# A change to a kernel

A Trainium2 kernel in raw Bass. Each change is traced through the code before it is run; then its result is given, and at the end why.

## The inputs

From the reference program:

~~~python
kernel_name = 'mk_flamingo_gated_d4_seqx_r8_2cd954'
~~~

The reference program's inputs, by name, type and shape:

~~~text
x: float32 [32, 64, 256]
ctx_2048: float32 [32, 64, 256]
mask_BxS2_bk0: bool [32, 64]
g_xattn: float32 [4]
g_ffn: float32 [4]
L0_ffn_gate_w: float32 [8, 256]
L0_ffn_w1: float32 [8, 256, 176]
L0_ffn_w3: float32 [8, 256, 176]
L0_ffn_w2: float32 [8, 176, 256]
L0_ffn_sw1: float32 [256, 352]
L0_ffn_sw3: float32 [256, 352]
L0_ffn_sw2: float32 [352, 256]
L1_xattn_Wq: float32 [256, 256]
L1_xattn_Wg: float32 [256, 256]
L1_xattn_bg: float32 [256]
L1_xattn_Wkv: float32 [512, 256]
L1_xattn_Wo: float32 [256, 256]
L1_ffn_router_w: float32 [8, 256]
L1_ffn_gate_w: float32 [8, 512, 256]
L1_ffn_up_w: float32 [8, 512, 256]
L1_ffn_down_w: float32 [8, 256, 512]
L2_xattn_Wq: float32 [256, 256]
L2_xattn_Wk: float32 [64, 256]
L2_xattn_Wv: float32 [64, 256]
L2_xattn_Wfc: float32 [256, 256]
L2_xattn_bfc: float32 [256]
L2_ffn_W1: float32 [7, 256, 256]
L2_ffn_Wg: float32 [7, 256, 256]
L2_ffn_W2: float32 [7, 256, 256]
L2_ffn_Ws1: float32 [256, 256]
L2_ffn_Wsg: float32 [256, 256]
L2_ffn_Ws2: float32 [256, 256]
L2_ffn_gate_w: float32 [256, 7]
L2_ffn_gate_b: float32 [7]
L2_ffn_biases: float32 [7]
L3_xattn_decay: float32 []
L3_xattn_W_in: float32 [256, 256]
L3_xattn_b_in: float32 [256]
L3_xattn_W_out: float32 [256, 256]
L3_xattn_b_out: float32 [256]
L3_xattn_gamma: float32 [256]
L3_xattn_beta: float32 [256]
L3_ffn_w1: float32 [1024, 256]
L3_ffn_w2: float32 [256, 1024]
~~~

## The kernel

This version passes the check below. Parts that the changes do not touch are left out, as marked.

~~~python
from contextlib import ExitStack
import numpy as np
import concourse.bass as bass
from concourse import mybir
ACT = mybir.ActivationFunctionType
ALU = mybir.AluOpType
AX = mybir.AxisListType
F32 = mybir.dt.float32
F32R = mybir.dt.float32r
BF16 = mybir.dt.bfloat16
F16 = mybir.dt.float16
I32 = mybir.dt.int32
# ... lines 13 to 15 left out
P = 128
D = 256
DC = D // P
BATCH, SEQ = 32, 64
TOK = BATCH * SEQ
TILES = TOK // P
BT = 4
BLK = BT * P
BLOCKS = TILES // BT
# ... lines 25 to 29 left out
RAW = 4096
# ... lines 31 to 40 left out
def build_program(nc, io):
    ctx = ExitStack()
    with ctx:
        def sb(name, shape, dt=F32):
            return ctx.enter_context(nc.sbuf_tensor(name, shape, dt))
        def sem(name):
            return ctx.enter_context(nc.semaphore(name))
        def sems(prefix, names):
            return [sem(prefix + "_" + name) for name in names.split()]
        X = sb("resid", [P, TILES, D])
# ... lines 51 to 62 left out
        xhi_at = nc.sbuf_base
        xhi = sb("xhi", [P, DC, TOK], F32R)
        xlo = sb("xlo", [P, DC, TOK], F32R)
        ctx_in_at = nc.sbuf_base
# ... lines 67 to 71 left out
        raw = sb("raw", [P, RAW])
# ... lines 73 to 80 left out
        bank = [ctx.enter_context(nc.psum_tensor(f"bank{i}", [P, 512], F32)) for i in range(8)]
        def over(name, base, at, shape, dt=F32):
            return nc.alloc_sbuf_tensor_at(name, shape, dt, offset=base + 4 * at)
# ... lines 84 to 105 left out
        def block_of(dram, i):
            v = dram.rearrange("b s d -> (b s) d").rearrange("(i k p) d -> i p k d", k=BT, p=P)
            return v[ds(i, 1)].rearrange("o p k d -> p (o k) d")
        passed = sem("passed")
        class Phase:
            def __init__(self, prefix, count):
                self.all = [sem(f"{prefix}_{i}") for i in range(count)]
# ... lines 113 to 122 left out
        def linker(eng, s, base=0):
            count = [0]
            def link(ins):
                ins.then_inc(s, 1)
                count[0] += 1
                eng.wait_ge(s, base + count[0])
# ... lines 129 to 131 left out
        weight.loaded, weight.turned, weight.ready = sems("weight", "loaded turned ready")
        weight_counts = [(0, 0, 0)]
        def count_weights(loaded, turned, ready):
            was = Names()
# ... lines 136 to 142 stand in the diff
        def setup_sync(sp):
            sp.dma_start(gates[:, 0:4], io["g_xattn"].partition_broadcast(P)).then_inc(small_loaded, 16)
# ... lines 145 to 151 stand in the diff
        def setup_gpsimd(pool):
# ... lines 153 to 157 left out
            pool.affine_select(out=ident[:, :], in_=ident[:, :], compare_op=ALU.not_equal, fill=1.0, base=0,
# ... lines 159 to 161 left out
        def setup_scalar(act):
            act.wait_ge(small_loaded, 48)
            act.activation(gates[:, :], gates[:, :], ACT.Tanh).then_inc(gates_set, 1)
        def setup_vector(dve):
            dve.memset(raw[:, :], 0.0).then_inc(gated_sems[2], 1)
        def setup_tensor(pe):
            pe.wait_ge(ident_set, 2)
        norm_sems = sems("norm", "stat rstd xn tp hi lo")
# ... lines 170 to 237 left out
        def make_scan():
# ... lines 239 to 243 left out
            def sync(sp):
                sp.dma_start(decay, io["L3_xattn_decay"].partition_broadcast(P)).then_inc(scan.loaded, 16)
            def gpsimd(pool):
                pool.memset(of_row, 0.0).then_inc(scan.masks, 1)
                for h in range(2):
                    pool.wait_ge(scan.masks, 1 + h)
                    pool.affine_select(out=of_row, in_=of_row, compare_op=ALU.not_equal, fill=1.0,
                                       base=1 - SEQ * (h + 1), pattern=[[1, SEQ]], channel_multiplier=1).then_inc(scan.masks, 1)
# ... lines 252 to 284 left out
        ctx_here = sems("ctx_here", "0 1 2 3")
# ... lines 286 to 292 left out
        def layer0_attention(before, done):
# ... lines 294 to 309 left out
            def sync(sp):
                for i in range(BLOCKS):
                    if i:
                        x_sync(sp, i)
                    sp.dma_start(context[:, i * BT:(i + 1) * BT, :], block_of(io["ctx_2048"], i)).then_inc(s.ctx[i], 16)
                    if i == 0:
                        mask_sync(sp)
                layer0_lead.sync(sp)
# ... lines 318 to 355 left out
            def vector_norm(dve, t, k):
                if not isinstance(t, int) or t >= RING:
                    hold(dve, s.in_ps, t - RING + 1)
# ... lines 359 to 365 stand in the diff
                        t = i * BT + k
                        dve.wait_ge(norm.stat, i * 2 * BT + BT)
                        dve.bn_aggr(ln_mv[:, t, :], ln_stat[:, t, :]).then_inc(norm.stat, 1)
                def masks():
                    dve.wait_ge(small_loaded, 48)
# ... lines 371 to 459 left out
            def sync(sp):
                if w_rows:
                    sp.dma_start(w_in[0:E, :], dram_w).then_inc(r.loaded, 16)
                else:
                    for c in range(DC):
                        sp.dma_start(w_in[:, c, :], dram_w[c * P:(c + 1) * P, :]).then_inc(r.loaded, 16)
                if dram_b is not None:
                    sp.dma_start(bias_in[:, 0, :], dram_b.partition_broadcast(P)).then_inc(r.loaded, 16)
                if dram_bias is not None:
                    sp.dma_start(bias_in[:, 1, :], dram_bias.partition_broadcast(P)).then_inc(r.loaded, 16)
# ... lines 470 to 520 left out
        whole_sems = sems("whole", "raw size total chain ternary tern shifted w_tp w up relu once prod peak pair rate turned "
                            "wholeT down acc")
        tern_raw = sems("tern_raw", "0 1 2")
        def make_ternary():
            w = Names()
            E, I = 8, 512
# ... lines 527 to 533 left out
            raw_m = [over(f"tern_raw{r}", work_at, at, [P, 3, MAT]) for r, at in enumerate(w.slot_at)]
# ... lines 535 to 545 left out
            def sync(sp, i, matrices=range(3)):
                for m in matrices:
                    name = ("L1_ffn_gate_w", "L1_ffn_up_w", "L1_ffn_down_w")[m]
                    src = io[name][expert(i)].rearrange("(a p) k -> p a k", p=P)
                    to = raw_m[slot_of[i]][:, m, :].rearrange("p (a k) -> p a k", k=I if m == 2 else D)
                    sp.dma_start(to, src).then_inc(tern_raw[slot_of[i]], 16)
# ... lines 552 to 564 left out
            def vector_scale(dve, i, to=bank[7]):
                n = expert(i)
                dve.wait_ge(total, i + 1)
                dve.tensor_scalar(w.mean[:, :, n], total_at(i, to), 1.0 / (I * D), QUANT_EPS, ALU.mult, ALU.max).then_inc(chain, 1)
# ... lines 569 to 620 left out
        ternary = make_ternary()
# ... lines 622 to 629 stand in the diff
        row1 = sb("row1", [P, 1])
# ... lines 631 to 637 stand in the diff
            def take(*shape, dt=F32):
# ... lines 639 to 651 left out
        def make_sorter(E, K, NT, EACH, use, gate, router, small, lay, p, rows, columns, biased, everywhere=False):
# ... lines 653 to 672 left out
            whole = [which.stop, NT, E]
# ... lines 674 to 803 left out
            return o
# ... lines 805 to 811 stand in the diff
                    sp.wait_ge(s.acc[K - 1], b - BACK_SLOTS)
# ... lines 813 to 844 left out
        def clear_gpsimd(pool, g):
            pool.memset(clear_row[:, :], 0.0).then_inc(made, 1)
            pool.memset(clear_place[:, :, :], 0.0).then_inc(made, 1)
            pool.iota(clear_int[:, 0:g.NT], [[P, g.NT]], base=g.K * TOK, channel_multiplier=1).then_inc(made, 1)
# ... lines 849 to 854 left out
            pool.iota(count_int[:, :], [[1, P]], base=0, channel_multiplier=0).then_inc(made, 1)
            pool.iota(row_int[:, :], [[0, 1]], base=1, channel_multiplier=1).then_inc(made, 1)
# ... lines 857 to 864 left out
        def sorted_experts(name, sublayer, split, turn, gate, before, done, g, experts, top, inner, shared_inner, router_args, at,
                           load_shared, load_routed, steps_at, beside):
            E, K, I, SI, NT = experts, top, inner, shared_inner, g.NT
            KR = I // DC
            EACH = DC * 2 * I + DC * D
            DOWN_AT = DC * 2 * I
# ... lines 871 to 876 left out
            LINES = len(lines)
            p = Names()
            (
                p.kept0, p.kept1, p.raw, p.hi0, p.lo0, p.stage0, p.stage1, p.stage2, p.hi, p.lo_late, p.lo, p.shift,
                p.up1, p.up2, p.silu, p.hid, p.ahi, p.alo, p.down, p.acc,
                p.ones, p.mask, p.ranks, p.chain, p.paid, p.where, p.which, p.lined, p.rows0, p.rows1, p.rows2, p.rows3
            ) = late.of("kept0 kept1 raw hi0 lo0 stage0 stage1 stage2 hi lo_late lo shift up1 up2 silu hid ahi alo down acc "
# ... lines 884 to 887 left out
            (
                s.here0, s.here1, s.here2, s.here3, s.in_ps, s.hi, s.lo, s.up, s.silu, s.act, s.turn_ps, s.ahi, s.alo, s.down, s.out,
                s.back0, s.back1, s.back2, s.back3, s.stat, s.acc
# ... lines 891 to 898 stand in the diff
            def gone_up_to(j):
                return was_gone[j % OUT_RING] + 16 * (j // OUT_RING + 1)
# ... lines 901 to 917 left out
            y_out = over(name + "_y", xhi_at, 3072, [P, OUT_RING, D])
# ... lines 919 to 943 left out
            LOW_PARTS, SCATTERED, LATE_AT = 4, 4, (7, 9)
            HIGH_BEHIND, LOW_BEHIND = {0: 3, 1: 4, 2: 5, 6: 6, 8: 7}, {1: 3, 2: 4, 3: 5, 7: 6, 9: 7}
            ORDER = tuple((n + E - STAGES) % E for n in range(E))
# ... lines 947 to 960 left out
            def up_w(w, mat, c, q):
                base = (mat * DC + c) * SI + chunks[q][0]
                return w[:, base:base + chunks[q][1]]
            def down_w(w, q):
                base = 2 * DC * SI + q * D
# ... lines 966 to 980 left out
            def early_scalar(act, x):
                if x < SHARED_PARTS:
                    act.wait_ge(p.raw, 16 * load_shared.count)
# ... lines 984 to 988 left out
            def sync(sp):
                def keep(i):
                    sp.wait_ge(norm.xn, (norm.first + i) * BT + BT)
                    sp.dma_start(g.tokens.rearrange("(i k p) d -> i p k d", k=BT, p=P)[i], through[i % 2][:, :, :]).then_inc(p.kept[i % 2], 16)
                for i in range(BLOCKS):
                    keep(i)
                for n in range(STAGES, 2 * STAGES):
                    sp.wait_ge(p.lo, (n - STAGES + 1) * LOW_PARTS)
                    routed(sp, n)
                for i in range(2):
                    sp.wait_ge(p.kept[i], 16 * 2)
                sp.wait_ge(norm.tp, (norm.first_tp + BLOCKS) * DC)
                for t in range(TILES):
                    if t >= LINES:
                        sp.wait_ge(sent[t % LINES], sent_up_to(t - LINES))
                    if t in LATE_AT:
                        n = 2 * STAGES + LATE_AT.index(t)
                        sp.wait_ge(p.lo_late, n - 2 * STAGES + 1)
                        routed(sp, n)
                    rows = g.tokens[t * P:(t + 1) * P, :].unsqueeze(1).to_broadcast([P, K, D])
                    sp.dma_start(lines[t % LINES][:, :, 0:D], rows).then_inc(p.rows[t % LINES], 16)
                for t in range(TILES - LINES, TILES):
                    sp.wait_ge(sent[t % LINES], sent_up_to(t))
                for j in range(NT):
                    if j >= AHEAD_IN:
                        sp.wait_ge(s.here[j % AHEAD_IN], 16 * (j // AHEAD_IN))
                    if j >= IN_RING:
                        sp.wait_ge(s.lo, j - IN_RING + 1)
                        sp.wait_ge(s.out, j - IN_RING + 1)
                    sp.dma_start(got[:, j % IN_RING, :], g.sorted[j * P:(j + 1) * P, :]).then_inc(s.here[j % AHEAD_IN], 16)
                    beside.sync(sp, j, s)
                for j in range(NT - OUT_RING, NT):
                    sp.wait_ge(gone[j % OUT_RING], gone_up_to(j))
                beside.bias_sync(sp)
                rows = g.outputs[0:K * TOK, :].rearrange("(k c q p) d -> c k p q d", k=K, q=2, p=P)
                for x, (a, b) in enumerate(BACK_PAIRS):
                    if x == len(BACK_PAIRS) - 2:
                        beside.context_sync(sp)
                    if x == len(BACK_PAIRS) - 1:
                        beside.behind_sync(sp)
                    for c in range(a, b):
                        for k in range(K):
                            sp.dma_start(y_back[:, (c + PAIRS // 2) % PAIRS, k], rows[c, k]).then_inc(s.back[x], 16)
# ... lines 1032 to 1037 stand in the diff
                    norm.gpsimd_rstd(pool, i)
                pool.iota(row_int, [[TOK, K], [P, TILES]], base=0, channel_multiplier=1).then_inc(p.ones, 1)
                pool.iota(at_int, [[P, NT]], base=0, channel_multiplier=0).then_inc(p.ones, 1)
                pool.iota(rank_int, [[-1, E]], base=E, channel_multiplier=0).then_inc(p.ones, 1)
# ... lines 1042 to 1048 left out
                for n in range(STAGES):
                    e = ORDER[n]
                    pool.wait_ge(p.hi, HIGH_PARTS * (n + 1))
                    for h in range(LOW_PARTS):
                        here = slice(e * EACH + h * EACH // LOW_PARTS, e * EACH + (h + 1) * EACH // LOW_PARTS)
                        pool.tensor_tensor(rlo[:, here], staging[:, n % STAGES, h * EACH // LOW_PARTS:(h + 1) * EACH // LOW_PARTS],
                                           rhi[:, here].bitcast(F32), ALU.subtract).then_inc(p.lo, 1)
# ... lines 1056 to 1058 left out
                def payload(t):
                    if t >= LINES:
                        pool.wait_ge(sent[t % LINES], sent_up_to(t - LINES))
                    pool.tensor_copy(lines[t % LINES][:, :, D:ROW], pay[:, t, :, :]).then_inc(p.lined, 1)
# ... lines 1063 to 1065 left out
                for t in range(TILES):
                    if t + 1 < TILES:
                        payload(t + 1)
                    if t and t % SCATTERED == 0:
                        pool.wait_ge(sent[(t - 1) % LINES], sent_up_to(t - 1))
                    pool.wait_ge(p.lined, t + 1)
                    pool.wait_ge(p.rows[t % LINES], 16 * (t // LINES + 1))
                    for k in range(K):
                        pool.indirect_dma_start(g.sorted, bass.IndirectOffsetOnAxis(ap=index[:, k, t:t + 1], axis=0),
                                                lines[t % LINES][:, k, :], None).then_inc(sent[t % LINES], 16)
                for j in range(NT):
                    pool.wait_ge(s.lo, j + 1)
                    if j == 0:
                        pool.sem_clear(late.range)
                    pool.wait_ge(s.out, j + 1)
                    pool.indirect_dma_start(g.outputs, bass.IndirectOffsetOnAxis(ap=dest[:, j:j + 1], axis=0),
                                            y_out[:, j % OUT_RING, :], None).then_inc(gone[j % OUT_RING], 16)
# ... lines 1083 to 1196 left out
            def vector_low_weights(dve, n):
                here = slice(ORDER[n] * EACH, (ORDER[n] + 1) * EACH)
# ... lines 1199 to 1387 left out
        def layer0_experts(before, done):
            EXPERTS, SHARED = 8, 2 * L0_I
            left = SHARED - 2 * P
            def load_shared(sp, to, signal):
                up = to[:, 0:2 * DC * SHARED].rearrange("p (m c i) -> p m c i", m=2, c=DC)
# ... lines 1393 to 1399 left out
            def load_routed(sp, e, to, signal):
                up = to[:, 0:DC * 2 * L0_I].rearrange("p (c m i) -> p c m i", c=DC, m=2)
# ... lines 1402 to 1475 left out
            def sync(sp):
                for t in range(RING - 1, TILES):
                    if t >= RING:
                        load_context(sp, (t,))
                    if t == RING - 1:
                        sp.wait_ge(weight.turned, was.turned + 4)
                        ternary.sync(sp, 6)
                    if t == RING + 4:
                        sp.wait_ge(ternary.tern_there, 5 * ternary.PER)
                        ternary.sync(sp, 7)
                sp.wait_ge(norm.rstd, norm.all_there)
# ... lines 1487 to 1681 left out
        quant_sems = sems("quant", "chain scale shifted tp turned")
# ... lines 1683 to 1721 left out
        def layer1_experts(before, done):
            E, K, I = 8, 2, 512
            IC = I // P
            NT = K * TILES + E - 1
            MAT, EACH = ternary.MAT, 3 * ternary.MAT
            ROW = D // 2 + 1
            GATE, UP, DOWN = 0, 1, 2
# ... lines 1729 to 1738 left out
            (
                s.raw, s.size, s.total, s.chain, s.gate, s.tern, s.shifted, s.w_tp, s.w, s.up, s.relu, s.once,
# ... lines 1741 to 1755 stand in the diff
            scratch = over("f1_scratch", work_at, 5072, [P, 3376])
            rows = [over(f"f1_rows{k}", work_at, 8448 + k * TILES * P // 2, [P, TILES, P], F16)[:, :, :] for k in range(K)]
            xT = over("f1_xT", xhi_at, 0, [P, 2, DC, BLK])
            rounded = over("f1_rounded", xhi_at, 2048, [P, 2, BT, D])
            row_out = over("f1_row_out", xhi_at, 4096, [P, 2, BT, ROW])
            columns = [over(f"f1_columns{k}", xhi_at, 5136 + k * TILES * NT, [P, TILES, 2, NT], F16)[:, :, :, :] for k in range(K)]
            xq = over("f1_xq", xhi_at, 0, [P, 2, DC, P], BF16)
            relu = over("f1_relu", xhi_at, 256, [P, 2, I])
            once = over("f1_once", xhi_at, 1280, [P, 2, I])
            prod = over("f1_prod", xhi_at, 2304, [P, 4, I])
            shifted = over("f1_shifted", xhi_at, 4352, [P, 2, I])
            wholeT = over("f1_wholeT", xhi_at, 5376, [P, 2, I], BF16)
            y_out = over("f1_y", xhi_at, 5888, [P, OUT_RING, D])
# ... lines 1769 to 1787 left out
            def sync(sp):
                router.sync(sp)
                for i in range(BLOCKS):
                    sp.wait_ge(p.rowed, i + 1)
                    sp.dma_start(tokens.rearrange("(i k p) d -> i p k d", k=BT, p=P)[i], row_out[:, i % 2, :, :]).then_inc(p.kept[i % 2], 16)
                layer2_early.sync(sp)
                sync_combine(sp, K, NT, outputs, y_back, s, gone_up_to)
            def gpsimd(pool):
                pool.wait_ge(*before)
                pool.sem_clear(late.range)
# ... lines 1798 to 1802 left out
                def gather(j):
                    if j >= FLIGHT:
                        pool.wait_ge(sent[j % FLIGHT], sent_up_to(j - FLIGHT))
                    pool.indirect_dma_start(got[:, j, :], None, tokens,
                                            bass.IndirectOffsetOnAxis(ap=sorter.token[:, j:j + 1], axis=0)).then_inc(sent[j % FLIGHT], 16)
                for j in range(LEAD):
                    if j >= FIRST_ROWS:
                        pool.wait_ge(s.up, j - FIRST_ROWS + 1)
                    gather(j)
# ... lines 1812 to 1818 stand in the diff
                act.wait_ge(p.shift, i + 1)
# ... lines 1820 to 1835 left out
            def scalar_in(act, j):
                act.wait_ge(s.in_ps, j + 1)
                if j >= 2:
                    act.wait_ge(s.up, j - 1)
# ... lines 1840 to 1855 left out
            def scalar_out(act, j):
# ... lines 1857 to 1863 stand in the diff
                for i in range(BLOCKS + 2):
# ... lines 1865 to 1927 left out
            def vector_quad(dve, link, j):
                four = slice(j, min(j + QUAD, NT))
                for x in range(four.start, four.stop):
                    dve.wait_ge(sent[x % FLIGHT], sent_up_to(x))
# ... lines 1932 to 1935 left out
            def vector_tile(dve, link, j):
                dve.wait_ge(s.relu, j + 1)
                dve.wait_ge(s.up, j + 1)
# ... lines 1939 to 2078 left out
        def layer2_attention(before, done):
# ... lines 2080 to 2115 left out
            raw = over("a2_raw", work_at, ternary.slot_at[0], [P, 9 * D])
# ... lines 2117 to 2142 left out
                tiles = io["ctx_2048"].rearrange("b s d -> (b s) d").rearrange("(t p) d -> t p d", p=P)
# ... lines 2144 to 2154 left out
            def sync(sp):
                tiles = io["ctx_2048"].rearrange("b s d -> (b s) d").rearrange("(t p) d -> t p d", p=P)
                layer2_weights.sync_first(sp)
                for i in range(1, TILES // RING):
                    for k in range(RING):
                        sp.wait_ge(s.ctx_ps, (i - 1) * (RING // PT) + k // PT + 1)
                        sp.dma_start(ctx_in[:, k, :], tiles[i * RING + k]).then_inc(ctx_here[k], 16)
                layer2_weights.sync_late(sp)
                for x in range(2):
                    layer2_entry.tokens(sp, x)
                sp.wait_ge(s.score, UNITS // PAIRS)
                layer2_entry.sync(sp)
                layer2_entry.tokens(sp, 2)
                sp.wait_ge(norm.rstd, norm.all_there)
# ... lines 2169 to 2480 left out
        def layer2_experts(before, done):
            E, K, I = 7, 3, 256
            IC = I // P
            NT = K * TILES + E - 1
            UP_COLS, DOWN_AT = 2 * I, DC * 2 * I
            EACH = DOWN_AT + IC * D
# ... lines 2487 to 2489 left out
            PIECE = EACH // PIECES
            GATHERS = 8
            GATE = gates[:, 6:7]
# ... lines 2493 to 2495 left out
            (
                p.raw, p.raw_late, _, p.shared, p.hi, p.lo, p.hi0, p.lo0, p.kept0, p.kept1, p.shift,
                p.mask, p.ranks, p.chain, p.which
            ) = gated_sems
            p.inverse, p.slots = sems("f2", "inverse slots")
            (
                p.up1, p.up2, p.silu, p.hid, p.down, p.hot, p.copied, p.added,
                s.in_ps, s.hi, s.lo, s.up, s.silu, s.act, s.turn_ps, s.ahi, s.alo, s.down, s.out,
                s.back0, s.back1, s.back2, s.back3, s.acc0, s.acc1, s.acc2
            ) = early.of("up1 up2 silu hid down hot copied added "
# ... lines 2506 to 2517 stand in the diff
            raw_s = over("f2_raw_shared", work_at, 3072, [P, EACH])
# ... lines 2519 to 2525 left out
            rows = [over(f"f2_rows{k}", base, at, [P, TILES, P], F16)[:, :, :] for k, (base, at) in enumerate(((xn_at, 0), (ctx_sb_at, 0), (work_at, 9504)))]
            columns = [over("f2_columns0", work_at, hot_at, [P, TILES, 2, NT], F16)[:, :, :, :],
                       over("f2_columns1", ctx_in_at, 0, [P, TILES, 2, NT], F16)[:, :, :, :],
# ... lines 2529 to 2531 left out
            xT_hi = over("f2_xT_hi", xhi_at, 0, [P, 2, DC, P], F32R)
            xT_lo = over("f2_xT_lo", xhi_at, 512, [P, 2, DC, P], F32R)
            silu = over("f2_silu", xhi_at, 1024, [P, 2, I])
            act32 = over("f2_act", xhi_at, 1536, [P, 2, I])
            aT_hi = over("f2_aT_hi", xhi_at, 2048, [P, 2, IC, P], F32R)
            aT_lo = over("f2_aT_lo", xhi_at, 2560, [P, 2, IC, P], F32R)
            y_out = over("f2_y", xhi_at, 3072, [P, OUT_RING, D])
            small, lay = taker(over("f2_places", mask_at, 0, [P, 392]), 392), taker(scratch, SCRATCH)
            router = make_router("f2", 2, taker(over("f2_logits", work_at, hot_at + TILES * NT, [P, 728]), 728), E, False, io["L2_ffn_gate_w"], io["L2_ffn_gate_b"], io["L2_ffn_biases"])
            norm = make_norm(5, split=1, turn=2)
            sorter = make_sorter(E, K, NT, EACH, 2, GATE, router, small, lay, p, rows, columns, True)
            shift = ln_ve
            through = (xn, ctx_sb)
            def load(sp, up_gate_down, to, signal):
                up = to[:, 0:DOWN_AT].rearrange("p (c m i) -> p c m i", c=DC, m=2)
                for mat in range(2):
                    sp.dma_start(up[:, :, mat, :], up_gate_down[mat].rearrange("(c p) i -> p c i", p=P)).then_inc(signal, 16)
# ... lines 2549 to 2560 left out
            def gpsimd_weights(pool, e):
                if e < STAGES:
                    pool.wait_ge(p.raw, STAGES * LOADS)
                else:
                    pool.wait_ge(p.raw_late, (E - STAGES) * LOADS)
                for h in range(PIECES):
                    here, there = slice(e * EACH + h * PIECE, e * EACH + (h + 1) * PIECE), slice(h * PIECE, (h + 1) * PIECE)
                    pool.tensor_copy(rhi[:, here], staging[:, e % STAGES, there]).then_inc(p.hi, 1)
                for h in range(PIECES):
                    here, there = slice(e * EACH + h * PIECE, e * EACH + (h + 1) * PIECE), slice(h * PIECE, (h + 1) * PIECE)
                    pool.wait_ge(p.hi, e * PIECES + h + 1)
                    pool.tensor_tensor(rlo[:, here], staging[:, e % STAGES, there], rhi[:, here].bitcast(F32), ALU.subtract).then_inc(p.lo, 1)
# ... lines 2573 to 2589 left out
            summary_context = over("f2_summary_context", xhi_at, DC * TOK, [P, TILES, D])
            POOLED, POOLED_T, TURNED, STATE, RESULT = bank[0], bank[1], bank[2:4], bank[4], bank[5]
            def load_weights(sp):
                sp.dma_start(raw_in, io["L3_xattn_W_in"].rearrange("(a p) k -> p a k", p=P)).then_inc(weight.loaded, 16)
                sp.dma_start(raw_out, io["L3_xattn_W_out"].rearrange("(a p) k -> p a k", p=P)).then_inc(weight.loaded, 16)
# ... lines 2595 to 2603 stand in the diff
                act.activation(flat(w_out), TURNED[1][:, :], ACT.Copy).then_inc(weight.ready, 1)
                act.wait_ge(m.given, 1)
                act.activation(pooled_rows, POOLED[0:BATCH, 0:D], ACT.Copy).then_inc(m.kept, 1)
# ... lines 2607 to 2612 left out
            def tensor_summary(pe):
                pe.wait_ge(weight.loaded, was_m.loaded + 16 * 4 + 16 * 2)
                for j, w in enumerate((raw_in, raw_out)):
                    for c in range(DC):
                        for a in range(DC):
                            tp = pe.transpose(TURNED[j][:, c * D + a * P:c * D + (a + 1) * P], w[:, a, c * P:(c + 1) * P], ident[:, :])
                tp.then_inc(weight.turned, 1)
# ... lines 2620 to 2626 stand in the diff
                                       start=b == 0, stop=b == BATCH - 2)
                mm.then_inc(m.given, 1)
# ... lines 2629 to 2705 left out
            layer2_entry.means, layer2_entry.deviations, layer2_entry.shift, layer2_entry.tokens = entry_means, entry_deviations, entry_shift, sync_tokens
# ... lines 2707 to 2713 stand in the diff
                load_context(sp)
                sync_combine(sp, K, NT, outputs, y_back, s, gone_up_to)
            def gpsimd(pool):
                pool.wait_ge(*before)
                pool.sem_clear(late.range)
# ... lines 2719 to 2725 left out
                def gather(j):
                    if j >= FLIGHT:
                        pool.wait_ge(sent[j % FLIGHT], sent_up_to(j - FLIGHT))
                    if j >= GATHERS:
                        pool.wait_ge(s.in_ps, j - GATHERS + 1)
                    pool.indirect_dma_start(got[:, j % GATHERS, :], None, tokens,
                                            bass.IndirectOffsetOnAxis(ap=sorter.token[:, j:j + 1], axis=0)).then_inc(sent[j % FLIGHT], 16)
                for j in range(GATHERS):
                    gather(j)
# ... lines 2735 to 2741 stand in the diff
                act.wait_ge(s.in_ps, j + 1)
                if j >= 2:
                    act.wait_ge(s.up, j - 1)
                act.activation(xT_hi[:, j % 2].rearrange("p c n -> p (c n)"), bank[j % 2][:, 0:DC * P], ACT.Copy).then_inc(s.hi, 1)
            def scalar(act):
# ... lines 2747 to 2772 left out
                for j in range(NT + 2):
                    if j < NT:
                        act.wait_ge(s.up, j + 1)
                        if j >= 2:
                            act.wait_ge(s.act, j - 1)
                        act.activation(silu[:, j % 2, :], bank[2 + j % 2][:, 0:I], ACT.Silu).then_inc(s.silu, 1)
# ... lines 2779 to 2786 left out
                    if j >= 2:
# ... lines 2788 to 2794 stand in the diff
                scalar_summary(act)
            CONTEXT_AT = 20
            SHARES_AT, SIZES_AT, SIGNS_AT = 12, (16, 18), tuple(range(26, 42, 2))
# ... lines 2798 to 2807 left out
            room = over("f2_whole_y", xhi_at, DC * TOK, [P, DC, TOK])
# ... lines 2809 to 2814 left out
            def vector_shared(dve, b, h):
                dve.wait_ge(p.copied, 2 * b + h + 1)
                at = flat(X[:, b * BT + 2 * h:b * BT + 2 * h + 2, :])
                dve.tensor_tensor(at, at, whole_y(b, h), ALU.add).then_inc(p.added, 1)
            def vector(dve):
# ... lines 2820 to 2846 left out
                for j in range(NT + 1):
                    if j < NT:
# ... lines 2849 to 2851 left out
                        dve.tensor_tensor(act32[:, j % 2, :], silu[:, j % 2, :], bank[2 + j % 2][:, I:2 * I], ALU.mult).then_inc(s.act, 1)
# ... lines 2853 to 2865 left out
                dve.wait_ge(p.added, 2 * BLOCKS)
# ... lines 2867 to 2896 left out
            def tensor(pe):
# ... lines 2898 to 2928 left out
                for j in range(NT + 2):
                    if j < NT:
# ... lines 2931 to 2939 left out
                        mm.then_inc(s.up, 1)
# ... lines 2941 to 2968 left out
        def make_whole_weights():
            w = Names()
            I = 1024
            IC = I // P
            MAT = I * D // P
            UP, DOWN = 0, 1
# ... lines 2975 to 2977 left out
            w.up, w.down = lay(DC, I, dt=BF16), lay(IC, D, dt=BF16)
# ... lines 2979 to 2985 left out
            whole = Names()
            (
                whole.raw, whole.size, whole.total, whole.chain, _, whole.tern, _, whole.w_tp, whole.w
            ) = whole_sems[0:9]
# ... lines 2990 to 2999 stand in the diff
                act.activation(tern[:, m, :], raw_m[:, m, :], ACT.Abs, accum_out=size_sum[:, m:m + 1]).then_inc(whole.size, 1)
            def sync_sizes(sp):
                sp.wait_ge(whole.size, was.size + 2)
                sp.dma_start(sizes, size_sum).then_inc(whole.raw, 16)
                sp.wait_ge(whole.raw, was.raw + 48)
                sp.dma_start(all_sums, sizes.rearrange("q m -> (q m)").partition_broadcast(P)).then_inc(whole.total, 16)
            links = []
            def vector_means(dve):
                dve.wait_ge(whole.total, was.total + 16)
                links.append(linker(dve, whole.chain, was.chain))
                link = links[0]
                link(dve.tensor_reduce(w.mean, all_sums.rearrange("p (q m) -> p m q", m=2), AX.X, ALU.add))
                link(dve.tensor_scalar(w.mean, w.mean, 1.0 / (I * D), QUANT_EPS, ALU.mult, ALU.max))
                link(dve.reciprocal(per_mean, w.mean))
                link(dve.tensor_scalar(w.out_factor, w.mean[:, DOWN:DOWN + 1], gates[:, 7:8], None, ALU.mult))
            def vector_op(m, op):
                def step(dve):
# ... lines 3017 to 3021 left out
                    else:
                        dve.tensor_scalar(tern[:, m, :], tern[:, m, :], 1.0, None, ALU.min).then_inc(whole.tern, 1)
                return step
            w.vector_steps = [vector_means] + [vector_op(m, op) for m in range(2) for op in range(3)]
            def tensor_turn(pe):
                for q in range(4):
                    m, half = divmod(q, 2)
                    pe.wait_ge(whole.tern, was.tern + m + 1)
# ... lines 3030 to 3032 left out
                    tp.then_inc(whole.w_tp, 1)
            def scalar_keep(act):
                for q in range(4):
                    act.wait_ge(whole.w_tp, was.w_tp + q + 1)
                    to = w.up[:, q, :] if q < 2 else flat(w.down[:, q % 2 * IC // 2:(q % 2 + 1) * IC // 2, :])
                    act.activation(to, bank[q][:, :].bitcast(BF16), ACT.Copy).then_inc(whole.w, 1)
            w.turned_from, w.w_sems, w.tern_there, w.w_there = tern, whole, was.tern + 2, was.w + 4
# ... lines 3040 to 3043 left out
        def layer3_attention(before, done):
            whole_weights.made = make_whole_weights()
            whole = whole_weights.made
# ... lines 3047 to 3051 left out
            assert lay.at <= whole.free, lay.at
            lay.at = whole.free
            lay.at = whole.free + 3 * TILES * P
# ... lines 3055 to 3063 left out
                s.masks, s.spread, s.normed, s.set, s.stat, s.rstd, s.affine, s.offset, s.scaled
# ... lines 3065 to 3071 stand in the diff
                dve.wait_ge(weight.loaded, was.loaded + 16 * 2)
# ... lines 3073 to 3078 stand in the diff
            def gpsimd(pool):
                pool.memset(spread, 0.0).then_inc(s.masks, 1)
                pool.wait_ge(s.masks, 1)
                at = spread.rearrange("r k (h t) -> r k h t", h=2)
                pool.affine_select(out=at, in_=at, compare_op=ALU.not_equal, fill=1.0, base=0,
# ... lines 3084 to 3176 left out
        def layer3_experts(before, done):
            I = 1024
            IC = I // P
            HALF = I // 2
            UP = 0
# ... lines 3182 to 3199 left out
            def sync(sp):
                with sp.Fori(0, BLOCKS) as i:
                    sp.wait_ge(s.acc, was.acc + i * BT + BT)
                    sp.dma_start(block_of(io["out"], i), X[:, ds(i * BT, BT), :]).then_inc(stored, 16)
                sp.wait_ge(stored, 16 * BLOCKS)
# ... lines 3205 to 3386 left out
    arrays, io = {}, {}
# ... lines 3388 to 3392 left out
        io[name] = nc.dram_tensor("in_" + name, a.shape, mybir.dt.from_np(a.dtype), kind="ExternalInput").ap()
# ... lines 3394 to 3396 left out
~~~

## The check

Each version is built for the chip and then run in the instruction-level simulator with its race detector on. The run must end, and the outputs must be finite and agree with the reference within bounds. A version can fail by a data race, a semaphore race, a deadlock, NaN or inf, wrong values, a read of memory that it has not written, or a refusal by the build. The simulator fills memory that was never written with NaN and refuses most reads of bytes that still belong to an earlier tile. The race detector takes semaphore waits and drains, with what follows from them, as order. Queue order serves between TensorE's matmuls and transposes, except in the row-tile case below; on another engine it does not order a compute instruction's write after an earlier compute instruction's read, whatever the distance. It also counts as data races, when nothing orders them, two engines on one PSUM bank and 32-partition quadrant, reads included; two matmuls from different row tiles of one tiling mode into one bank and quadrant; and two Pool instructions in which different Q7 cores both read or both write the same 16 partitions, the cores being counted from each operand's start partition. A wait on an engine's compute instruction covers its earlier compute instructions. Most reads of SBUF or PSUM bytes last written under another tensor's name are refused, padding included.

## Change 1, to the kernel above

~~~diff
--- before.py
+++ after.py
@@ -136,7 +136,7 @@
             was.loaded, was.turned, was.ready = weight_counts[-1]
             weight_counts.append((was.loaded + loaded, was.turned + turned, was.ready + ready))
             return was
-        x_loaded, small_loaded = sems("x_loaded", "0 1 2 3"), sem("small_loaded")
+        landed, small_loaded = sems("landed", "0 1 2 3"), sem("small_loaded")
         mask_at = nc.sbuf_base
         mask_in = sb("mask_in", [P, TILES, P], U8)
         const_set, gates_set, ident_set = sem("const_set"), sem("gates_set"), sem("ident_set")
@@ -145,7 +145,7 @@
             sp.dma_start(gates[:, 4:8], io["g_ffn"].partition_broadcast(P)).then_inc(small_loaded, 16)
             x_sync(sp, 0)
         def x_sync(sp, i):
-            sp.dma_start(X[:, BT * i:BT * i + BT, :], block_of(io["x"], i)).then_inc(x_loaded[i], 16)
+            sp.dma_start(X[:, BT * i:BT * i + BT, :], block_of(io["x"], i)).then_inc(landed[i], 16)
         def mask_sync(sp):
             sp.dma_start(mask_in[:, :, :].rearrange("p t k -> p (t k)"),
                          io["mask_BxS2_bk0"].rearrange("b s -> (b s)").partition_broadcast(P)).then_inc(small_loaded, 16)
@@ -359,7 +359,7 @@
                 norm.vector_tile(dve, t, k, xn[:, k, :])
             def vector(dve):
                 def stats(i):
-                    dve.wait_ge(x_loaded[i], 16)
+                    dve.wait_ge(landed[i], 16)
                     for t in range(i * BT, (i + 1) * BT):
                         next_stat(dve, t)
                     for k in range(BT):
@@ -622,8 +622,8 @@
         layer3_lead = Names()
         layer1_weights = Names()
         made, cleared = sem("made"), sem("cleared")
-        sent, gone = sems("sent", "0 1 2 3"), sems("gone", "0 1 2 3")
-        scattered = [(0,) * 8]
+        sent, gone = sems("sent", "0 1 2 3"), sems("gone", "0 1 2 3") + landed
+        scattered = [(0,) * 12]
         tri = sb("tri", [P, P], F16)
         all_one = sb("all_one", [P, P], F16)
         counting = sb("counting", [P, P], F16)
@@ -631,7 +631,7 @@
         count_int = over("count_int", xhi_at, 512, [P, P], I32)
         row_int = over("row_int", xhi_at, 640, [P, 1], I32)
         FLIGHT, TABLES = 4, 10
-        IN_RING, OUT_RING, AHEAD_IN = 7, 4, 4
+        IN_RING, OUT_RING, AHEAD_IN = 7, 8, 4
         ROW = D + 2
         def taker(area, size):
             used_up = [0]
@@ -805,7 +805,7 @@
         BACK_SLOTS, BACK = 12, ((0, 2), (2, 5), (5, 8), (8, 12), (12, 16))
         def sync_combine(sp, K, NT, outputs, y_back, s, moved_up_to):
             for j in range(NT - OUT_RING, NT):
-                sp.wait_ge(gone[j % FLIGHT], moved_up_to(j))
+                sp.wait_ge(gone[j % OUT_RING], moved_up_to(j))
             back = outputs[0:K * TOK, :].rearrange("(k t p) d -> k p t d", k=K, p=P)
             for c, (a, b) in enumerate(BACK):
                 if b > BACK_SLOTS:
@@ -891,8 +891,8 @@
             ) = early.of("here0 here1 here2 here3 in_ps hi lo up silu act turn_ps ahi alo down out "
                          "back0 back1 back2 back3 stat acc")
             s.here, s.back = (s.here0, s.here1, s.here2, s.here3), (s.back0, s.back1, s.back2, s.back3)
-            was_sent, was_gone = scattered[-1][0:4], scattered[-1][4:]
-            scattered.append(tuple(was_sent[r] + 16 * K * len(range(r, TILES, LINES)) * (r < LINES) for r in range(4))
+            was_sent, was_gone = scattered[-1][0:FLIGHT], scattered[-1][FLIGHT:]
+            scattered.append(tuple(was_sent[r] + 16 * K * len(range(r, TILES, LINES)) * (r < LINES) for r in range(FLIGHT))
                              + tuple(was_gone[r] + 16 * len(range(r, NT, OUT_RING)) for r in range(OUT_RING)))
             def sent_up_to(t):
                 return was_sent[t % LINES] + 16 * K * (t // LINES + 1)
@@ -1032,6 +1032,7 @@
             def gpsimd(pool):
                 pool.wait_ge(*before)
                 pool.sem_clear(early.range)
+                pool.sem_clear(range(landed[0].num, landed[-1].num + 1))
                 router.gpsimd(pool)
                 for i in range(BLOCKS):
                     pool.wait_ge(norm.stat, sublayer * 2 * TILES + (i + 1) * 2 * BT)
@@ -1741,15 +1742,16 @@
                 s.prod, s.peak, s.pair, s.rate, s.turned, s.wholeT, s.down, s.acc1
             ) = whole_sems
             s.back, s.acc = (s.back0, s.back1, s.back2, s.back3), (s.acc0, s.acc1)
-            was_sent, was_gone = scattered[-1][0:4], scattered[-1][4:]
-            scattered.append(tuple(was[r] + 16 * len(range(r, NT, FLIGHT)) for was in (was_sent, was_gone) for r in range(FLIGHT)))
+            was_sent, was_gone = scattered[-1][0:FLIGHT], scattered[-1][FLIGHT:]
+            scattered.append(tuple(was_sent[r] + 16 * len(range(r, NT, FLIGHT)) for r in range(FLIGHT))
+                             + tuple(was_gone[r] + 16 * len(range(r, NT, OUT_RING)) for r in range(OUT_RING)))
             PAIRS = (NT + 1) // 2
             QUAD = 4
             chain0 = ternary.CHAIN
             def sent_up_to(j):
                 return was_sent[j % FLIGHT] + 16 * (j // FLIGHT + 1)
             def gone_up_to(j):
-                return was_gone[j % FLIGHT] + 16 * (j // FLIGHT + 1)
+                return was_gone[j % OUT_RING] + 16 * (j // OUT_RING + 1)
             got = over("f1_got", work_at, 0, [P, NT, ROW])
             y_back = over("f1_back", work_at, ternary.slot_at[0] + 9 * D, [P, K, BACK_SLOTS, D])
             got_step3 = got[:, :, D // 2]
@@ -1812,7 +1814,7 @@
                 for j in range(NT):
                     pool.wait_ge(s.out, j + 1)
                     pool.indirect_dma_start(outputs, bass.IndirectOffsetOnAxis(ap=sorter.dest[:, j:j + 1], axis=0),
-                                            y_out[:, j % OUT_RING, :], None).then_inc(gone[j % FLIGHT], 16)
+                                            y_out[:, j % OUT_RING, :], None).then_inc(gone[j % OUT_RING], 16)
                     if j + LEAD < NT:
                         gather(j + LEAD)
             def scalar_norm(act, i):
@@ -1857,7 +1859,7 @@
                 act.wait_ge(s.down, j + 1)
                 act.wait_ge(s.pair, j // 2 + 1)
                 if j >= OUT_RING:
-                    act.wait_ge(gone[j % FLIGHT], gone_up_to(j - OUT_RING))
+                    act.wait_ge(gone[j % OUT_RING], gone_up_to(j - OUT_RING))
                 act.activation(y_out[:, j % OUT_RING, :], bank[7][:, 0:D], ACT.Copy, scale=out_scale[:, j:j + 1]).then_inc(s.out, 1)
             def scalar(act):
                 act.wait_ge(*before)
@@ -2506,12 +2508,13 @@
                          "in_ps hi lo up silu act turn_ps ahi alo down out "
                          "back0 back1 back2 back3 acc0 acc1 acc2")
             p.kept, s.back, s.acc = (p.kept0, p.kept1), (s.back0, s.back1, s.back2, s.back3), (s.acc0, s.acc1, s.acc2)
-            was_sent, was_gone = scattered[-1][0:4], scattered[-1][4:]
-            scattered.append(tuple(was[r] + 16 * len(range(r, NT, FLIGHT)) for was in (was_sent, was_gone) for r in range(FLIGHT)))
+            was_sent, was_gone = scattered[-1][0:FLIGHT], scattered[-1][FLIGHT:]
+            scattered.append(tuple(was_sent[r] + 16 * len(range(r, NT, FLIGHT)) for r in range(FLIGHT))
+                             + tuple(was_gone[r] + 16 * len(range(r, NT, OUT_RING)) for r in range(OUT_RING)))
             def sent_up_to(j):
                 return was_sent[j % FLIGHT] + 16 * (j // FLIGHT + 1)
             def gone_up_to(j):
-                return was_gone[j % FLIGHT] + 16 * (j // FLIGHT + 1)
+                return was_gone[j % OUT_RING] + 16 * (j // OUT_RING + 1)
             rhi = over("f2_rhi", work_at, L2_WEIGHTS, [P, E * EACH], F32R)
             rlo = over("f2_rlo", work_at, L2_WEIGHTS + E * EACH, [P, E * EACH], F32R)
             staging = over("f2_staging", xhi_at, 0, [P, STAGES, EACH])
@@ -2595,9 +2598,11 @@
                 sp.dma_start(bias_in, io["L3_xattn_b_in"].partition_broadcast(1)).then_inc(weight.loaded, 16)
                 sp.dma_start(bias_out, io["L3_xattn_b_out"].partition_broadcast(1)).then_inc(weight.loaded, 16)
             def load_context(sp):
-                sp.wait_ge(s.up, CONTEXT_AT)
                 for i in range(BLOCKS):
-                    sp.dma_start(summary_context[:, i * BT:(i + 1) * BT, :], block_of(io["ctx_2048"], i)).then_inc(m.here, 16)
+                    for h in range(2):
+                        sp.wait_ge(s.up, CONTEXT_AT + 3 * (2 * i + h))
+                        at = i * BT + 2 * h
+                        sp.dma_start(summary_context[:, at:at + 2, :], block_of(io["ctx_2048"], i)[:, 2 * h:2 * h + 2, :]).then_inc(m.here, 16)
             def scalar_summary(act):
                 act.wait_ge(weight.turned, was_m.turned + 1)
                 act.activation(flat(w_in), TURNED[0][:, :], ACT.Copy).then_inc(weight.ready, 1)
@@ -2620,7 +2625,7 @@
                 pe.wait_ge(scan.chain, scan.ready)
                 for i in range(BLOCKS):
                     if i == 0:
-                        pe.wait_ge(m.here, 16 * BLOCKS)
+                        pe.wait_ge(m.here, 16 * 2 * BLOCKS)
                     for k in range(BT):
                         b = 2 * (i * BT + k)
                         mm = pe.matmul(POOLED[0:BATCH, 0:D], scan.strip[:, BATCH - 2 - b:2 * BATCH - 2 - b], summary_context[:, i * BT + k, :],
@@ -2707,7 +2712,10 @@
             layer2_entry.weights = router.vector_weights
             def sync(sp):
                 sync_tokens(sp, AHEAD)
-                sp.wait_ge(s.up, 2)
+                for m in range(2):
+                    sp.wait_ge(s.up, 1 + 5 * m)
+                    layer3_lead.sync_raw(sp, m)
+                sp.wait_ge(s.up, 11)
                 load_weights(sp)
                 layer3_lead.sync(sp)
                 layer3_lead.sync_sizes(sp)
@@ -2735,7 +2743,7 @@
                 for j in range(NT):
                     pool.wait_ge(s.out, j + 1)
                     pool.indirect_dma_start(outputs, bass.IndirectOffsetOnAxis(ap=sorter.dest[:, j:j + 1], axis=0),
-                                            y_out[:, j % OUT_RING, :], None).then_inc(gone[j % FLIGHT], 16)
+                                            y_out[:, j % OUT_RING, :], None).then_inc(gone[j % OUT_RING], 16)
                     if j + GATHERS < NT:
                         gather(j + GATHERS)
             def scalar_in(act, j):
@@ -2788,7 +2796,9 @@
                         i = j - 2
                         act.wait_ge(s.down, i + 1)
                         if i >= OUT_RING:
-                            act.wait_ge(gone[i % FLIGHT], gone_up_to(i - OUT_RING))
+                            act.wait_ge(gone[i % OUT_RING], gone_up_to(i - OUT_RING))
+                        if i in (4, 6):
+                            act.wait_ge(p.added, i - 3)
                         act.activation(y_out[:, i % OUT_RING, :], bank[6 + i % 2][:, 0:D], ACT.Copy).then_inc(s.out, 1)
                     if j in SIZES_AT:
                         layer3_lead.scalar_size(act, SIZES_AT.index(j))
@@ -2990,10 +3000,10 @@
             was = whole_used
             raw_m = work[:, raw_at:raw_at + 2 * MAT].rearrange("p (m k) -> p m k", m=2)
             w.CHAIN = 8
-            def sync(sp):
-                for m, name in ((UP, "L3_ffn_w1"), (DOWN, "L3_ffn_w2")):
-                    sp.dma_start(raw_m[:, m, :].rearrange("p (a k) -> p a k", k=I if m == DOWN else D),
-                                 io[name].rearrange("(a p) k -> p a k", p=P)).then_inc(whole.raw, 16)
+            def sync(sp, m):
+                name = ("L3_ffn_w1", "L3_ffn_w2")[m]
+                sp.dma_start(raw_m[:, m, :].rearrange("p (a k) -> p a k", k=I if m == DOWN else D),
+                             io[name].rearrange("(a p) k -> p a k", p=P)).then_inc(whole.raw, 16)
             def scalar_size(act, m):
                 if m == 0:
                     act.wait_ge(whole.raw, was.raw + 32)
@@ -3065,7 +3075,6 @@
             ) = late.of("masks spread normed set stat rstd affine offset scaled")
             was = count_weights(loaded=16 * 2, turned=0, ready=0)
             def lead_sync(sp):
-                whole.sync(sp)
                 sp.dma_start(affine[:, 0, :], io["L3_xattn_gamma"].partition_broadcast(P)).then_inc(weight.loaded, 16)
                 sp.dma_start(affine[:, 1, :], io["L3_xattn_beta"].partition_broadcast(P)).then_inc(weight.loaded, 16)
             def vector_affine(dve):
@@ -3073,6 +3082,7 @@
                 dve.tensor_scalar(gain, affine[:, 0, :], gates[:, 3:4], None, ALU.mult).then_inc(s.affine, 1)
                 dve.tensor_scalar(offset, affine[:, 1, :], gates[:, 3:4], None, ALU.mult).then_inc(s.affine, 1)
             layer3_lead.sync, layer3_lead.sync_sizes, layer3_lead.scalar_size = lead_sync, whole.sync_sizes, whole.scalar_size
+            layer3_lead.sync_raw = whole.sync
             layer3_lead.vector_steps = whole.vector_steps + [vector_affine]
             def sync(sp):
                 pass
~~~

### Trace

1. The diff, hunk by hunk:
 - `x_loaded` becomes `landed`: four semaphores, in `x_sync` and the `stats` wait.
 - `gone` becomes four own semaphores plus `landed` (8); `scattered` starts with 12 zeros.
 - `OUT_RING` goes from 4 to 8. It shapes `y_out` in three expert layers.
 - `sync_combine` indexes `gone` by `OUT_RING`.
 - `sorted_experts`: slices 0:4 and 4: of the tally; Pool clears the `landed` range.
 - Layer 1 experts: tally, `gone_up_to`, scatter increment and ACT wait all use `OUT_RING`.
 - Layer 2 experts: the same, plus an ACT wait on `p.added` for tiles 4 and 6.
 - `load_context`: 8 half-block DMAs into `summary_context`, each behind its own `s.up` count; the matmul wait doubles to 128.
 - Layer 2 `sync`: the raw weights come at `s.up` 1 and 6, the rest at 11.
 - `whole.sync` takes `m`; `lead_sync` loses its call; `layer3_lead.sync_raw` is set.

2. Do the tally lengths agree? `scattered = [(0,) * 12]`, FLIGHT is 4, so `was_gone` has 8 entries. Layer 0 appends 4 + 8. Layers 1 and 2 append `range(FLIGHT)` plus `range(OUT_RING)`, again 12. For layer 1, NT = 2*16+7 = 39: slots 0 to 6 get 5 scatters (+80), slot 7 gets 4 (+64). The last OUT_RING tiles 31..38 cover each residue once. The counts agree.

3. Reuse of `landed`: each reaches 16 from the x load. DVE waits `landed[i] >= 16`. Layer 0 Pool does `pool.wait_ge(*before)` and then clears numbers `landed[0].num` to `landed[-1].num`. Could a later wait for `gone[4] >= 16` be met by the old 16? The first such waiter in layer 0 sits behind tile 12 or the final SP drain. Tile data depend on the token scatters that Pool issues after the clear, so the waiter follows it. The DVE waits stand before the attention that `before` stands for. The definition of `before` is left out, but `early.range` is cleared under the same wait. Nothing printed opposes this order.

4. Layer 1 space: `y_out = over("f1_y", xhi_at, 5888, [P, OUT_RING, D])` now covers words 5888 to 5888+8*256 = 7936. `xhi` and `xlo` hold DC*TOK = 4096 words each, so the pair ends at 8192. It fits. `f1_columns1` starts at 5136+16*39 = 5760 and ends at 6384; the old ring (to 6912) already covered it. No other printed layer 1 tensor lies in 6912..7936.

5. Layer 1 ring: tile j=8 writes slot 0 after `gone[0] >= was + 16`, the completion of scatter 0. A middle tile, j=20, uses slot 4 and waits `gone_up_to(12)` = was + 32. The last, j=38, slot 6, waits `gone_up_to(30)` = was + 64. Each wait names the previous reader of its slot. The ring is sound.

6. Layer 0 space: `y_out` at 3072 now runs to 3072+2048 = 5120 instead of 4096, so its slots 4..7 enter `xlo`. What else lives there is on left-out lines 901 to 943. No verdict rests on this.

7. Layer 2 space: `y_out = over("f2_y", xhi_at, 3072, [P, OUT_RING, D])` also reaches 5120. Slots: 4 at 4096, 5 at 4352, 6 at 4608, 7 at 4864. Two printed tensors start at word 4096 of the same base: `room = over("f2_whole_y", xhi_at, DC * TOK, [P, DC, TOK])` and `summary_context = over("f2_summary_context", xhi_at, DC * TOK, [P, TILES, D])`.

8. Against `room`: are slots 4..7 written before DVE has read the shared outputs? A half block is two tiles, 512 words. If laid out in order, halves 0 and 1 cover slots 4,5 and 6,7. ACT waits `p.added >= 1` before tile 4 and `>= 3` before tile 6, and increments follow each `vector_shared` add. In linear order that covers both halves; the layout and the call order of `whole_y` are left out. The new waits account for this neighbour.

9. Against `summary_context`: tile t occupies 4096+256t, so tiles 0..3 are exactly `y_out` slots 4..7. SP runs `sp.wait_ge(s.up, CONTEXT_AT + 3 * (2 * i + h))`. For i=0, h=0 it waits 20 and then DMAs `summary_context[:, 0:2, :]`, words 4096..4607, slots 4 and 5. For i=0, h=1 it waits 23 and DMAs words 4608..5119, slots 6 and 7. The last half, at 41, goes to tiles 14 and 15, outside the ring.

10. Is the ring finished with slots 4..7 by then? NT = 3*16+6 = 54. ACT writes slot 4 for tiles 4, 12, 20, 28, 36, 44, 52, and slots 5, 6 and 7 likewise to 53, 46 and 47. `s.up` = 20 is raised by the up matmul of tile 19. ACT's output of tile 20 needs `s.down >= 21`, which comes later in the pipeline. Its waits before the write are `s.down` and `gone[4]` for tile 12; neither names `m.here`. Nothing makes it follow or precede the DMA into the same words. SP in turn waits only on `s.up`, not on `gone` or `s.out`.

11. Does any other line close it? The only consumer of `m.here` printed is `pe.wait_ge(m.here, 16 * 2 * BLOCKS)` in the tensor summary, for its matmuls. SP issues the loads before `sync_combine`, which holds the waits on `gone[46..53]`. So ACT's write of tile 20 and the context DMA both write slot 4 with no order, and the scatter of tile 20, reading `y_out[:, 4, :]`, is unordered with that DMA too. Before the change the ring ended at 3072+1024 = 4096, precisely where `summary_context` begins, so no bytes were shared.

12. Consequences beyond the race: if tile 28 or later lands last, the summary matmul for tiles 0..3 reads bytes last written as `f2_y`. That would be a refused read, but it comes after the unordered writes.

13. Remaining hunks. `load_context` issues 8 DMAs of 16 on one semaphore; the reader waits for all 128, the full total, so no partial count matters. Raw weights: 32 in all, matching `was.raw + 32`; `sync_raw` is called for m=0 and 1 before `sync_sizes`. Their destination in `work` comes at `s.up` 1 and 6, against 2 before; what it overlays is left out.

14. Forecast: the counts and the semaphore reuse hold. The enlarged layer 2 ring shares words 4096..5119 with context tiles 0..3, loaded while the ring is still cycling. This is unordered on every schedule and met before the late refused read. A data race is expected.

Verdict before the run: it fails with a data race (chance of passing: 5 in 100).

### Result

The version failed with a data race.

~~~text
RaceCondition: Single-core race (core 0)
WRITE(f2_summary_context_126) without proper synchronization with prior op READ(f2_y_123) that updates landed_1 to 192, but this WRITE only waited on landed_1 >= 176 since its last clear or decrement (16 increments before that are not counted). Both are SDMA packets (numbered per (queue, engine) ring, over the whole run, in the order their producers registered them): prior is packets on SWDGE queue 0 (qPoolDynamic) engines 0,1,2,3,4,5,6,7,8,9,10,11,12,13,14,15 (#183 on engine 0); current is packets on HWDGE queue of SP (qSPDynamicHW) engines 0,1,2,3,4,5,6,7,8,9,10,11,12,13,14,15 (#242 on engin [cut]
Prior Instruction I-1882 :  PL DMACopy out=[dt.float32@f2_outputs_set:[[256, 13056], [1, 256]]] in=[dt.float32@f2_y_123_set+1280:[[2048, 128], [1, 256]], dt.uint32@f2_places_124_set+115:[[392, 128], [1, 1]], R[Pool_last_index_1880]] queue=qPoolDynamic mode=Copy oob_is_err=True cce_op=AluOpType.bypass single_packet=False ant_dge_precooked=False  update:S[landed_1]+=16
Current Instruction I-570 :  SP DMACopy wait:S[early_11]>=20 out=[dt.float32@f2_summary_context_126_set:[[4096, 128], [256, 2], [1, 256]]] in=[dt.float32@in_ctx_2048_set:[[256, 128], [32768, 2], [1, 256]]] queue=qSPDynamicHW mode=Copy oob_is_err=True cce_op=AluOpType.bypass single_packet=False ant_dge_precooked=True  update:S[late_29]+=16
~~~

## Trying a fix

Steps 9 to 11 found it: the SP load (`early_11 >= 20`) writes over `f2_y+1280`, slot 5, whose scatter raises `landed_1` to 192, with only 176 waited for. Context tiles 0 to 3 must follow the last scatters from slots 4 to 7; `xhi` and `xlo` offer no other room.

~~~diff
--- before.py
+++ after.py
@@ -2599,9 +2599,14 @@
                 sp.dma_start(bias_out, io["L3_xattn_b_out"].partition_broadcast(1)).then_inc(weight.loaded, 16)
             def load_context(sp):
-                for i in range(BLOCKS):
-                    for h in range(2):
-                        sp.wait_ge(s.up, CONTEXT_AT + 3 * (2 * i + h))
-                        at = i * BT + 2 * h
-                        sp.dma_start(summary_context[:, at:at + 2, :], block_of(io["ctx_2048"], i)[:, 2 * h:2 * h + 2, :]).then_inc(m.here, 16)
+                for x in (*range(2, 2 * BLOCKS), 0, 1):
+                    i, h = divmod(x, 2)
+                    if x >= 2:
+                        sp.wait_ge(s.up, CONTEXT_AT + 3 * x)
+                    else:
+                        for j in range(NT - OUT_RING, NT):
+                            if j % OUT_RING // 2 == 2 + x:
+                                sp.wait_ge(gone[j % OUT_RING], gone_up_to(j))
+                    at = i * BT + 2 * h
+                    sp.dma_start(summary_context[:, at:at + 2, :], block_of(io["ctx_2048"], i)[:, 2 * h:2 * h + 2, :]).then_inc(m.here, 16)
             def scalar_summary(act):
                 act.wait_ge(weight.turned, was_m.turned + 1)
~~~

Half 0 now waits for scatters 52 and 53, half 1 for 46 and 47: the last readers of slots 4 to 7. Each scatter follows its ACT write. The other six halves lie beyond word 5120 and keep their counts; `m.here` still totals 128. A deadlock would need the PE summary to stand before the last down matmuls, which its use of banks 2 and 3 makes unlikely. A race hidden at a later half remains possible. Chance of passing: 84 in 100.

The patched version passed the check.

The pass confirms that the loads of context tiles 0 to 3 now follow the last scatters from slots 4 to 7, and that no deadlock arises; the patched version was not run on a chip. It cures the fault. It gives up the overlap of two half loads with the ring's tail.

## Why change 1 failed

The deciding rule is in the Trainium skill's page "DMA: Bandwidth & Descriptors": a DMA is known to be finished, its reads included, once its full completion count has arrived, and nothing orders DMAs across engines. A count on `s.up` is an earlier pipeline stage.

Before the change, space alone protected these lines: the ring ended where the context begins.

A chip could be harmed: a scatter could send context data, and later ACT tiles could overwrite loaded context (not run).

The trace in hindsight. Steps 9 to 11 decided it, and they hold: tiles 0..3 "are exactly `y_out` slots 4..7", and SP waits "only on `s.up`, not on `gone` or `s.out`".

Step 11's example was tile 20 in slot 4. The reported pair is the slot 5 scatter, likely tile 13's, under the same overlap.

Step 12's refused read was not reported. In the patched version the context loads are the last writers of those words.

Steps 6 and 8 rested on left-out lines, as did the destination of the raw weights in step 13. The patched version keeps all three rings, the `landed` reuse, the raw loads and the `p.added` waits, so the pass settles those doubts for the check. It does not show whether the `p.added` waits were needed.

To carry over. When a ring constant grows, add start plus new size for every buffer shaped by it and compare the end with each overlay on the same base. For an overlay now shared and loaded after the ring's use, make the load follow the completion of the last readers of the shared slots, by a wait on their semaphores or on something ordered after them. A count of an earlier pipeline stage does not give that.
